# A change to a kernel

A Trainium2 kernel in raw Bass. Each change is traced through the code before it is run; then its result is given, and at the end why.

## The inputs

The reference program's inputs, by name, type and shape:

~~~text
x: float32 [8, 256, 128]
ctx_1024: float32 [8, 256, 128]
mask_BxS2_bf0: bool [8, 256]
g_xattn: float32 [2]
g_ffn: float32 [2]
L0_xattn_Wq: float32 [128, 1024]
L0_xattn_Wk: float32 [128, 1024]
L0_xattn_Wv: float32 [128, 1024]
L0_xattn_Wo: float32 [1024, 128]
L0_xattn_bo: float32 [128]
L0_ffn_W1: float32 [8, 128, 512]
L0_ffn_b1: float32 [8, 512]
L0_ffn_W2: float32 [8, 256, 128]
L0_ffn_b2: float32 [8, 128]
L0_ffn_Wr: float32 [128, 8]
L0_ffn_br: float32 [8]
L1_xattn_w1: float32 [128, 512]
L1_xattn_b1: float32 [512]
L1_xattn_w2: float32 [512, 128]
L1_xattn_b2: float32 [128]
L1_xattn_g1: float32 [128]
L1_xattn_beta1: float32 [128]
L1_xattn_g2: float32 [128]
L1_xattn_beta2: float32 [128]
L1_xattn_g3: float32 [128]
L1_xattn_beta3: float32 [128]
L1_ffn_gate_w: float32 [8, 128]
L1_ffn_w_gate: float32 [8, 128, 256]
L1_ffn_w_up: float32 [8, 128, 256]
L1_ffn_w_down: float32 [8, 256, 128]
~~~

## The kernel

This version passes the check below. Parts that the changes do not touch are left out, as marked.

~~~python
import math
import concourse.bass as bass
from concourse import mybir
from contextlib import ExitStack
f32 = mybir.dt.float32
f32r = mybir.dt.float32r
u8 = mybir.dt.uint8
ALU = mybir.AluOpType
ACT = mybir.ActivationFunctionType
AX = mybir.AxisListType
B, N, D = 8, 256, 128
HEADS, DH = 16, 64
PAIRS = HEADS // 2
INNER = HEADS * DH
E, H = 8, 256
DFF = 512
T = 128
QB = N // T
TILES = B * QB
CH = 4
CHUNKS = TILES // CH
W = CH * T
U = 2
UNITS = B // U
# ... lines 25 to 29 left out
def ds(start, size):
    return bass.ds(start, size)
def at_least(eng, sem, value):
    if isinstance(value, int) and value <= 0:
        return
    eng.wait_ge(sem, value)
def waits_alone(eng, const, *waits):
    held = [(sem, value if isinstance(value, int) else eng.to_reg(value)) for sem, value in waits]
# ... lines 38 to 40 left out
def build(nc, x, ctx_in, mask, g_xattn, g_ffn, Wq, Wk, Wv, Wo, bo, m0_W1, m0_b1, m0_W2, m0_b2, m0_Wr, m0_br,
          w1, b1, w2, b2, g1, beta1, g2, beta2, g3, beta3, m1_gate, m1_wg, m1_wu, m1_wd, out):
    stack = ExitStack()
    with stack:
        def sb(name, shape, dt=f32):
            return stack.enter_context(nc.sbuf_tensor(name, shape, dt))
        def sem(name):
            return stack.enter_context(nc.semaphore(name))
        P = [stack.enter_context(nc.psum_tensor(f"bank{i}", [128, 512], f32)) for i in range(8)]
        X = sb("X", [128, TILES * D])
# ... lines 51 to 57 left out
        ident = sb("ident", [128, 128])
# ... lines 59 to 64 left out
        RAW = sb("RAW", [128, 3 * INNER])
# ... lines 66 to 73 left out
        MASK = sb("MASK", [128, B * N], u8)
# ... lines 75 to 83 left out
        ARENA = sb("ARENA", [128, 6144])
        VB = ARENA[:, 0:2048].rearrange("p (q c) -> p q c", q=QB)
        SP = [ARENA[:, 2048 + 768 * i:2816 + 768 * i] for i in range(2)]
# ... lines 87 to 89 left out
        PT = [ARENA[:, 3584 + 384 * i:3968 + 384 * i] for i in range(2)]
        OT = ARENA[:, 4352:4608]
# ... lines 92 to 95 left out
        XTHI = sb("XTHI", [128, TILES * T], f32r)
        XTLO = sb("XTLO", [128, TILES * T], f32r)
# ... lines 98 to 101 left out
        B2S = sb("B2S", [E, D])
        WRF = sb("WRF", [128, 2 * 128])
        WRHI = sb("WRHI", [128, 2 * 128], f32r)
        WRLO = sb("WRLO", [128, 2 * 128], f32r)
        BRB = sb("BRB", [128, E])
# ... lines 107 to 114 stand in the diff
        RV = [sb(f"RV{k}", [128, CH]) for k in range(6)]
        WGT = sb("WGT", [128, CH, E])
        WSL = sb("WSL", [128, CH * E])
        WTS = sb("WTS", [E, W])
        L1W1 = sb("L1W1", [128, DFF])
        L1W2 = sb("L1W2", [128, DFF // 128, D])
        UP = ARENA[:, 0:2048]
        YS = ARENA[:, 2048:3072]
        CU = ARENA[:, 3072:4096]
        YR = ARENA[:, 4096:6144]
# ... lines 125 to 127 left out
        YT = RAW[:, 0:2048]
# ... lines 129 to 132 left out
        def s(name):
            if name not in S:
                S[name] = sem(name)
            return S[name]
# ... lines 137 to 144 left out
        for name in ("x_loaded proj_loaded wo_loaded rows_loaded bcast_loaded mask_loaded gates_loaded wr_loaded "
                     "w2_loaded l1w_loaded out_stored pool_const ident_ready rows_zero wrf_zero "
                     "stat_done aggr_done mv_done rstd_ready gate_ready cbar_sum "
                     "wt_ready wt_act wt_dve cols_ready cols_done g_ready ghi_done glo_done wvo_ready wvo_done wr_split wr_act wv_act wv_dve "
                     "xn_ready c_loaded xct_ready xchi_done xclo_done mb_ready cbar_done "
                     "neg_kept kp_ready khi_done klo_done v_ready v_done s0_ready s1_ready neg_done exp_done recip_done norm_done "
                     "ta_ready tb_ready pta_done ptb_done ot_ready ot_done acc_ready tail_chain tail_done "
# ... lines 152 to 176 left out
        bK, bV, bS0, bS1, bO, bA = P[0], P[1], P[2], P[3], P[6], P[7]
        bT = (P[4], P[5])
        def pe_proj(pe, b, hp):
# ... lines 180 to 183 left out
            for h in range(2):
                g = ds((2 * hp + h) * D, D)
# ... lines 186 to 188 left out
            if hp % 2 == 0:
                at_least(pe, s("v_done"), b * (PAIRS // 2) + hp // 2)
                cols = ds(hp * 128, 256)
                for q in range(QB):
                    t = ds(q * T, T)
                    for k, (l, r) in enumerate(((XCHI, WVHI), (XCHI, WVLO), (XCLO, WVHI))):
                        last = pe.matmul(bV[:, q * 256:(q + 1) * 256], l[:, t], r[:, cols], start=k == 0, stop=k == 2)
                last.then_inc(s("v_ready"), 1)
        def pe_scores(pe, b, hp):
# ... lines 198 to 203 left out
            q0, q1 = ds(N, T), ds(N + T, T)
# ... lines 205 to 211 left out
        def pe_transpose_probs(pe, b, hp):
# ... lines 213 to 215 left out
            for h, ready, done in ((0, "ta_ready", "pta_done"), (1, "tb_ready", "ptb_done")):
                at_least(pe, s(done), n)
                for k, c in enumerate((h * T, 2 * T + h * N, 2 * T + h * N + T)):
                    last = pe.transpose(bT[h][:, k * T:(k + 1) * T], p[:, c:c + T], ident[:, :])
# ... lines 220 to 234 left out
        def pe_uniform(pe, b):
            at_least(pe, s("tail_done"), b)
# ... lines 237 to 246 left out
        def pe_operands(pe, b):
# ... lines 248 to 250 left out
            for k in range(QB):
                pe.transpose(bK[:, k * T:(k + 1) * T], CS[:, k, :], ident[:, :])
            for k in range(QB):
                last = pe.transpose(bK[:, N + k * T:N + (k + 1) * T], XN[:, k * T:(k + 1) * T], ident[:, :])
            last.then_inc(s("xct_ready"), 1)
        def pe_attention(pe, b, first, final):
            pe_proj(pe, b, 0)
            if not first:
                pe_values(pe, b - 1, PAIRS - 2)
            for hp in range(PAIRS):
# ... lines 261 to 263 left out
                elif not final:
# ... lines 265 to 267 left out
                elif hp == 1 and not first:
# ... lines 269 to 271 left out
                elif not first:
# ... lines 273 to 277 left out
                elif not first:
                    pe_project(pe, b - 1, PAIRS - 2 + hp)
        def act_k_hi(act, b, hp):
            n = b * PAIRS + hp
            act.wait_ge(s("kp_ready"), n + 1)
            act.activation(KHI[hp % 2][:, :], bK[:, :], ACT.Copy).then_inc(s("khi_done"), 1)
        def act_v(act, b, hp):
            act.wait_ge(s("v_ready"), b * (PAIRS // 2) + hp // 2 + 1)
            act.activation(VB[:, :, hp * 128:hp * 128 + 256], bV[:, :].rearrange("p (q c) -> p q c", q=QB),
                           ACT.Copy).then_inc(s("v_done"), 1)
        def act_out(act, b, hp):
            act.wait_ge(s("ot_ready"), b * PAIRS + hp + 1)
            act.activation(OT[:, :], bO[:, 0:N], ACT.Copy).then_inc(s("ot_done"), 1)
        BLOCKS = ((0, T, 0), (T, T, 1), (2 * T, N, 2), (2 * T + N, N, 3))
        def act_operands(act, b):
            act.wait_ge(s("xct_ready"), b + 1)
            act.activation(XCHI[:, :], bK[:, :], ACT.Copy).then_inc(s("xchi_done"), 1)
        def act_attention(act, b, first, final):
            act_k_hi(act, b, 0)
            act_v(act, b, 0)
            if not first:
                act_out(act, b - 1, PAIRS - 2)
            for hp in range(PAIRS):
                n = b * PAIRS + hp
                k = hp % 2
                for c, w, i in BLOCKS:
                    if i == 2:
                        if hp < PAIRS - 1:
                            act_k_hi(act, b, hp + 1)
                        elif not final:
# ... lines 308 to 312 left out
                    elif i == 3 and hp == 1 and not first:
# ... lines 314 to 317 left out
        def dve_k_lo(dve, b, hp):
            n = b * PAIRS + hp
            dve.wait_ge(s("khi_done"), n + 1)
            dve.tensor_tensor(KLO[hp % 2][:, :], bK[:, :], KHI[hp % 2][:, :].bitcast(f32), ALU.subtract
# ... lines 322 to 327 left out
        def dve_bias(dve, b):
            x3 = X[:, ds(b * N, N)].rearrange("p (q d) -> p q d", q=QB)
            dve.tensor_tensor(x3, x3, TGBO[:, :].unsqueeze(1).to_broadcast([128, QB, D]), ALU.add
                              ).then_inc(s("tail_chain"), 1)
        def dve_tail(dve, b):
# ... lines 333 to 336 left out
            for q in range(QB):
                xq = X[:, ds(b * N + q * D, D)]
# ... lines 339 to 342 left out
            for q in range(QB):
                xq = X[:, ds(b * N + q * D, D)]
                i = dve.scalar_tensor_tensor(out=xq, in0=bA[:, N:N + D], scalar=FCOL[:, q:q + 1], in1=xq,
                                             op0=ALU.mult, op1=ALU.add)
            i.then_inc(s("tail_done"), 1)
        def dve_flags(dve, b):
            c = s("tail_chain")
            at_least(dve, s("tail_done"), b)
# ... lines 351 to 354 left out
        def dve_normalise(dve, b):
            at_least(dve, s("xct_ready"), b)
            for q in range(QB):
                i = dve.tensor_scalar(XN[:, q * D:(q + 1) * D], X[:, ds(b * N + q * D, D)],
                                      MV[:, ds(b * QB + q, 1), 0:1].rearrange("p a c -> p (a c)"),
                                      RSTD[:, ds(b * QB + q, 1)], ALU.subtract, ALU.mult)
            i.then_inc(s("xn_ready"), 1)
        def dve_operands(dve, b):
# ... lines 363 to 365 left out
            dve.tensor_tensor(XCLO[:, :], bK[:, :], XCHI[:, :].bitcast(f32), ALU.subtract).then_inc(s("xclo_done"), 1)
        def dve_attention(dve, b, first, final):
            at_least(dve, s("neg_done"), 4 * b * PAIRS)
            for lo, n, k in ((0, T, 0), (T, N, 0)):
                i = dve.scalar_tensor_tensor(out=MB[:, lo:lo + n], in0=MASK[:, ds(b * N, n)], scalar=-BIG,
# ... lines 371 to 373 left out
            for hp in range(PAIRS):
# ... lines 375 to 385 left out
                if hp == 2 and not first:
# ... lines 387 to 389 left out
                elif not final:
# ... lines 391 to 394 left out
                if hp == 1:
                    if not first:
# ... lines 397 to 406 left out
                elif not first:
                    dve_probs(dve, b - 1, PAIRS - 1)
                if hp == 3 and not first:
                    dve_stats(dve, X, (b - 1) * QB, QB, CHUNKS + b - 1, (s("tail_done"), b))
                if hp == PAIRS - 2 and not final:
                    dve_normalise(dve, b + 1)
        def pool_attention(pool, b, first):
            for hp in range(PAIRS):
# ... lines 415 to 421 left out
                w1e = ds(b * 2 * H, 2 * H)
                if hp == 4 and not first:
                    pool_rstd(pool, (b - 1) * QB, QB, CHUNKS + b - 1)
# ... lines 425 to 427 left out
                if hp == 5:
                    pool.wait_ge(s("w1hi_split"), b + 1)
                    pool.tensor_tensor(W1LO[0][:, w1e], W1RAW[:, :], W1HI[0][:, w1e].bitcast(f32), ALU.subtract
                                       ).then_inc(s("w1lo_split"), 1)
        G_START = 0
        G_ATT = G_START + CHUNKS
# ... lines 434 to 441 stand in the diff
            waits_alone(dve, s("ident_ready"), (s("aggr_done"), ONE + g), *([written] if written else []))
            for t in range(n):
                l = dve.bn_stats(STAT[:, t * 6:(t + 1) * 6], cols(t))
            l.then_inc(s("stat_done"), 1)
            waits_alone(dve, s("ident_ready"), (s("stat_done"), ONE + g + 1), (s("mv_done"), ONE + g))
# ... lines 447 to 450 left out
            dve.tensor_tensor(MV[:, ds(tile, n), :], AGGR[:, 0:n, :], EPS2[:, 0:n, :], ALU.add).then_inc(s("mv_done"), 1)
        def pool_rstd(pool, tile, n, g):
            waits_alone(pool, s("ident_ready"), (s("mv_done"), ONE + g + 1))
            pool.tensor_tensor(RSTD[:, ds(tile, n)], MV[:, ds(tile, n), 1:2].rearrange("p t c -> p (t c)"), HALF[:, 0:n],
                               ALU.pow).then_inc(s("rstd_ready"), 1)
        for m in range(2):
            for name in ("n_ready xt_ready xthi_done xtlo_done lt_ready lt_done lg_ready lg_done route exp_ready "
                         "w_ready wsl_done wt_ready wt_done b2_ready up_a up_g sil_done h_done y_ready acc_chain "
                         "chunk_done").split():
                s(f"m{m}_{name}")
# ... lines 461 to 466 stand in the diff
            for t in range(CH):
                tile = c * CH + t
                l = dve.tensor_scalar(XNS[:, t * D:(t + 1) * D], X[:, ds(tile * D, D)],
                                      MV[:, ds(tile, 1), 0:1].rearrange("p a c -> p (a c)"),
                                      RSTD[:, ds(tile, 1)], ALU.subtract, ALU.mult)
            l.then_inc(s(f"m{m}_n_ready"), 1)
        def pe_next_transposed(pe, m, c):
            pe.wait_ge(s(f"m{m}_n_ready"), c + 1)
            at_least(pe, s(f"m{m}_lg_done"), c)
# ... lines 476 to 490 stand in the diff
            cols = ds(c * W, W)
            pe.wait_ge(s(f"m{m}_xtlo_done"), c + 1)
            at_least(pe, s(f"m{m}_lt_done"), c)
# ... lines 494 to 509 stand in the diff
            full = [128, CH, E]
            step = [c * ROUTE + (0, 6, DIFF_STEP)[part]]
            def then(i):
                i.then_inc(chain, 1)
                step[0] = step[0] + 1
                dve.wait_ge(chain, step[0])
            def over(v):
                return v[:, :].unsqueeze(2).to_broadcast(full)
# ... lines 518 to 524 stand in the diff
                then(dve.tensor_reduce(RV[0][:, :], lg, AX.X, ALU.max))
                then(dve.tensor_tensor(first, lg, over(RV[0]), ALU.is_equal))
                then(dve.tensor_tensor(first, first, RANK[:, :, :], ALU.mult))
                then(dve.tensor_reduce(RV[1][:, :], first, AX.X, ALU.max))
                then(dve.tensor_tensor(first, first, over(RV[1]), ALU.is_equal))
                then(dve.scalar_tensor_tensor(out=second, in0=first, scalar=-BIG, in1=lg, op0=ALU.mult, op1=ALU.add))
            elif part == 1:
                then(dve.tensor_reduce(RV[2][:, :], second, AX.X, ALU.max))
                then(dve.tensor_tensor(second, second, over(RV[2]), ALU.is_equal))
                then(dve.tensor_tensor(second, second, RANK[:, :, :], ALU.mult))
                then(dve.tensor_reduce(RV[1][:, :], second, AX.X, ALU.max))
                then(dve.tensor_tensor(RV[3][:, :], RV[2][:, :], RV[0][:, :], ALU.subtract))
                then(dve.tensor_tensor(second, second, over(RV[1]), ALU.is_equal))
            else:
                dve.wait_ge(s(f"m{m}_exp_ready"), c + 1)
                then(dve.tensor_scalar(RV[5][:, :], RV[4][:, :], 1.0, None, ALU.add))
                then(dve.reciprocal(RV[5][:, :], RV[5][:, :]))
                then(dve.tensor_tensor(RV[4][:, :], RV[4][:, :], RV[5][:, :], ALU.mult))
                then(dve.tensor_tensor(first, first, over(RV[5]), ALU.mult))
                then(dve.tensor_tensor(second, second, over(RV[4]), ALU.mult))
                then(dve.tensor_tensor(WGT[:, :, :], first, second, ALU.add))
        def pool_second_weight(pool, m, c):
            pool.wait_ge(s(f"m{m}_route"), c * ROUTE + DIFF_STEP - 1)
            pool.tensor_tensor(RV[4][:, :], EULER[:, :], RV[3][:, :], ALU.pow).then_inc(s(f"m{m}_exp_ready"), 1)
        def dve_chunk(dve, m, c, first, final):
# ... lines 550 to 558 stand in the diff
                    dve.wait_ge(q("sil_done"), n)
                    dve.wait_ge(q("up_g"), n)
                    if m == 0:
                        l = dve.scalar_tensor_tensor(out=HT[e % 2][:, j, :], in0=P[2 * j + 1][:, :],
                                                     scalar=COLS[:, e * 4 + 2 + j:e * 4 + 3 + j], in1=SIL[j][:, :],
                                                     op0=ALU.add, op1=ALU.mult)
                    else:
# ... lines 566 to 571 stand in the diff
                    dve.wait_ge(q("route"), (c + 1) * ROUTE)
                    dve.wait_ge(q("acc_chain"), ONE + c * combs)
                    dve.tensor_copy(WSL[:, :], WGT[:, :, :].rearrange("p t e -> p (t e)")).then_inc(q("wsl_done"), 1)
                    dve.wait_ge(q("wsl_done"), c + 1)
                    if not first and m == 0:
                        dve_stats(dve, X, (c - 1) * CH, CH, G_MIX + c - 1, (q("chunk_done"), ONE + c))
                if e == 1 and m == 0:
                    dve.wait_ge(q("b2_ready"), c + 1)
                    dve.wait_ge(q("chunk_done"), ONE + c)
# ... lines 581 to 591 stand in the diff
            dve.wait_ge(q("y_ready"), c * E + e + 1)
            dve.wait_ge(q("acc_chain"), ONE + c * combs + e + (combs - E))
            if m == 1 and e == 0:
                dve.wait_ge(q("chunk_done"), ONE + c)
            y = P[4 + e % 2]
# ... lines 597 to 603 left out
                                                 op0=ALU.mult, op1=ALU.add)
            l.then_inc(q("acc_chain"), 1)
        def dve_update(dve, m, c):
            dve.wait_ge(s(f"m{m}_acc_chain"), ONE + (c + 1) * (E + 1 - m))
            xc = X[:, ds(c * W, W)]
# ... lines 609 to 618 stand in the diff
            dve_chunk(dve, m, CHUNKS - 1, False, True)
            dve_combine(dve, m, CHUNKS - 1, LAST)
            dve_update(dve, m, CHUNKS - 1)
            if m == 0:
                dve_stats(dve, X, (CHUNKS - 1) * CH, CH, G_MIX + CHUNKS - 1, (s("m0_chunk_done"), ONE + CHUNKS))
        def pe_up(pe, m, c, e):
            for j in range(2):
                pe.wait_ge(s(f"m{m}_h_done"), H0 + 2 * (c * E + e - 1) + j + 1)
                for bank, col, ready in ((P[2 * j], j, "up_a"), (P[2 * j + 1], 2 + j, "up_g")):
                    wc = slice(e * 2 * H + col * 128, e * 2 * H + (col + 1) * 128)
                    for n, (l_, r_) in enumerate(((W1HI[m], XTHI), (W1HI[m], XTLO), (W1LO[m], XTHI))):
                        l = pe.matmul(bank[:, :], l_[:, wc], r_[:, ds(c * W, W)], start=n == 0, stop=n == 2)
                    l.then_inc(s(f"m{m}_{ready}"), 1)
        def pe_down(pe, m, c, e):
            combs = E + 1 - m
            pe.wait_ge(s(f"m{m}_h_done"), H0 + 2 * (c * E + e) + 2)
            if e >= 2:
                pe.wait_ge(s(f"m{m}_acc_chain"), ONE + c * combs + combs - E + e - 1)
            elif not (isinstance(c, int) and c == 0):
                pe.wait_ge(s(f"m{m}_acc_chain"), ONE + c * combs + e - 1)
            for t in range(CH):
                for j in range(2):
                    l = pe.matmul(P[4 + e % 2][:, t * D:(t + 1) * D], HT[e % 2][:, j, t * T:(t + 1) * T],
                                  W2S[m][:, (2 * e + j) * D:(2 * e + j + 1) * D], start=j == 0, stop=j == 1)
# ... lines 643 to 649 stand in the diff
                    pe.wait_ge(q("route"), (c + 1) * ROUTE)
                    pe.wait_ge(q("lg_done"), c + 1)
                    for t in range(CH):
                        l = pe.transpose(P[6][0:E, t * T:(t + 1) * T], WGT[:, t, :], ident[:, :])
                    l.then_inc(q("wt_ready"), 1)
                if e == 0 and not first:
                    pe_down(pe, m, c - 1, LAST)
                if e == 1 and m == 0:
                    pe.wait_ge(q("wt_done"), c + 1)
# ... lines 659 to 676 stand in the diff
            pe_chunk(pe, m, CHUNKS - 1, False, True)
            pe_down(pe, m, CHUNKS - 1, LAST)
# ... lines 679 to 692 stand in the diff
                    act.wait_ge(q("up_a"), n + 1)
                    act.wait_ge(q("h_done"), H0 + n - 1)
# ... lines 695 to 702 stand in the diff
            act_chunk(act, m, CHUNKS - 1, False, True)
        for name in ("d_loaded0 d_loaded1 dy_ready dyt_ready dyt_done dgb_done ds_ready dneg_done dexp_done drcp_done dt_ready dpt_done "
                     "dav_ready dres_done dconst dh_ready dh_done dfin_chain").split():
            s(name)
        LAST_UNIT = 3 * UNITS - 1
# ... lines 708 to 710 left out
        def s_bank(n, v):
            return P[2 * (n % 2) + v]
        def t_bank(n, v):
            return P[4 + 2 * (n % 2) + v]
        def buf(a, n, width):
            return a[:, (n % 2) * width:(n % 2 + 1) * width]
        def hidden(n, m):
            return buf(UPT if m < 2 else UP, n, U * 512)[:, (m % 2) * W:(m % 2 + 1) * W]
        def decoder_loads(sp):
            for k in range(UNITS):
                if k < 2:
                    sp.wait_ge(s("m0_chunk_done"), ONE + CHUNKS)
# ... lines 723 to 726 left out
        def final_store(sp):
            for c in range(CHUNKS):
                sp.wait_ge(s("m1_chunk_done"), ONE + c + 1)
                sp.dma_start(outt[:, c * CH:(c + 1) * CH, :], X[:, c * W:(c + 1) * W].rearrange("p (t d) -> p t d", d=D)
                             ).then_inc(s("out_stored"), 16)
            sp.wait_ge(s("out_stored"), 16 * CHUNKS)
        def blocks_of(stage):
            return ((0, N), (N, N)) if stage == 1 else ((0, T), (T, N))
        def dve_unit_normalised(dve, n):
            stage, k = n // UNITS, n % UNITS
            src, group = ((X, G_MIX), (YR, G_SELF), (YR, G_CROSS))[stage]
            dve.wait_ge(s("rstd_ready"), group + k + 1)
            at_least(dve, s("dres_done"), n - 1)
            for t in range(U * QB):
                tile = k * U * QB + t
                l = dve.tensor_scalar(buf(YS, n, U * N)[:, t * D:(t + 1) * D], src[:, tile * D:(tile + 1) * D],
                                      MV[:, tile, 0:1], RSTD[:, tile:tile + 1], ALU.subtract, ALU.mult)
# ... lines 744 to 767 left out
        def dve_unit_residual(dve, n):
# ... lines 769 to 782 left out
            l.then_inc(s("dres_done"), 1)
        def dve_unit_fed(dve, n):
# ... lines 785 to 787 left out
            dve.tensor_tensor(YR[:, k * W:(k + 1) * W], t_bank(n, 0)[:, :], buf(YS, n, U * N), ALU.add
                              ).then_inc(s("dres_done"), 1)
        def dve_unit_stats(dve, n):
            stage, k = n // UNITS, n % UNITS
            dve_stats(dve, YR, k * U * QB, U * QB, (G_SELF + k, G_CROSS + k, G_FF[k])[stage], (s("dres_done"), n + 1))
        def dve_unit_final(dve, k):
            fc = s("dfin_chain")
            full = [128, U * QB, D]
            y = YR[:, k * W:(k + 1) * W]
            y3 = y.rearrange("p (t d) -> p t d", d=D)
            dve.wait_ge(s("rstd_ready"), G_FF[k] + 1)
            for t in range(k * U * QB, (k + 1) * U * QB):
                l = dve.tensor_scalar(YR[:, t * D:(t + 1) * D], YR[:, t * D:(t + 1) * D], MV[:, t, 0:1], RSTD[:, t:t + 1],
                                      ALU.subtract, ALU.mult)
            l.then_inc(fc, 1)
            dve.wait_ge(fc, 4 * k + 1)
            dve.tensor_tensor(y3, y3, BC[:, 5, :].unsqueeze(1).to_broadcast(full), ALU.mult).then_inc(fc, 1)
            dve.wait_ge(fc, 4 * k + 2)
            dve.tensor_tensor(y3, y3, BC[:, 6, :].unsqueeze(1).to_broadcast(full), ALU.add).then_inc(fc, 1)
            dve.wait_ge(fc, 4 * k + 3)
            xs = X[:, k * W:(k + 1) * W]
            dve.tensor_tensor(xs, xs, y, ALU.add).then_inc(fc, 1)
            dve_stats(dve, X, k * U * QB, U * QB, G_DEC[k], (fc, 4 * k + 4))
        def dve_decoder(dve):
# ... lines 812 to 816 left out
            for n in range(LAST_UNIT + 1):
                if n < 2 * UNITS:
                    dve_unit_max(dve, n)
                if n >= 1:
                    dve_unit_stats(dve, n - 1)
                if n < LAST_UNIT:
# ... lines 823 to 837 stand in the diff
            if stage == 1:
                pe.wait_ge(s(f"d_loaded{n % 2}"), 16 * ((n - UNITS) // 2 + 1))
            for v in range(U):
                pe.wait_ge(s("dy_ready"), U * n + v + 1)
                for k in range(QB):
                    c = v * N + k * D
                    l = pe.transpose(s_bank(n, v)[:, k * T:(k + 1) * T], buf(YS, n, U * N)[:, c:c + D], ident[:, :])
                if stage == 1:
                    for k in range(QB):
                        c = v * N + k * D
                        l = pe.transpose(s_bank(n, v)[:, N + k * T:N + (k + 1) * T], buf(CU, n, U * N)[:, c:c + D],
                                         ident[:, :])
# ... lines 850 to 859 left out
        def pe_unit_probs(pe, n):
            stage = n // UNITS
            up = buf(UP, n, U * 512)
            for v in range(U):
                pe.wait_ge(s("dexp_done"), U * QB * n + (v + 1) * QB)
                at_least(pe, s("dpt_done"), U * (n - 2) + v + 1)
                for k in range(4 if stage == 1 else 3):
                    c = v * 512 + k * T
                    l = pe.transpose(t_bank(n, v)[:, k * T:(k + 1) * T], up[:, c:c + T], ident[:, :])
# ... lines 869 to 881 left out
        def pe_unit_hidden(pe, n):
            k = n - 2 * UNITS
            pe.wait_ge(s("dyt_done"), U * (n + 1))
            for m, bank in enumerate((t_bank(n, 0), t_bank(n, 1), s_bank(n, 0), s_bank(n, 1))):
                if m == 0 and k < 2:
                    pe.wait_ge(s("dpt_done"), U * (n - 1))
                pe.matmul(bank[:, :], L1W1[:, m * 128:(m + 1) * 128], buf(YT, n, U * 512)[:, 0:W], start=True, stop=True
# ... lines 889 to 897 left out
        def pe_decoder(pe):
            pe_unit_transposed(pe, 0)
            pe_unit_scores(pe, 0)
            for n in range(LAST_UNIT + 1):
                if n < 2 * UNITS:
                    pe_unit_probs(pe, n)
                if n < LAST_UNIT:
                    pe_unit_transposed(pe, n + 1)
                if n < 2 * UNITS:
                    pe_unit_values(pe, n)
                if n + 1 < 2 * UNITS:
                    pe_unit_scores(pe, n + 1)
                elif n < LAST_UNIT:
# ... lines 911 to 916 stand in the diff
                act.wait_ge(s("dyt_ready"), U * n + v + 1)
                width = N if stage == 2 else 512
                yt = buf(YT, n, U * 512)[:, v * width:(v + 1) * width]
                if stage == 0:
                    l = act.activation(yt[:, 0:N], s_bank(n, v)[:, 0:N], ACT.Copy)
# ... lines 922 to 925 left out
                if stage == 1:
                    l = act.activation(yt[:, N:2 * N], s_bank(n, v)[:, N:2 * N], ACT.Copy)
# ... lines 928 to 938 left out
        def act_unit_probs(act, n):
            w = 512 if n >= UNITS else 3 * T
            for v in range(U):
                act.wait_ge(s("dt_ready"), U * n + v + 1)
                act.activation(buf(UPT, n, U * 512)[:, v * 512:v * 512 + w], t_bank(n, v)[:, 0:w], ACT.Copy
# ... lines 944 to 951 left out
        def act_decoder(act):
            act_unit_transposed(act, 0)
            for n in range(LAST_UNIT + 1):
                if n < 2 * UNITS:
                    act_unit_exp(act, n)
                    act_unit_probs(act, n)
                    act_unit_transposed(act, n + 1)
                else:
                    act_unit_relu(act, n, 0)
# ... lines 961 to 966 stand in the diff
                sp.dma_start(W1RAW[:, 0:H], m1_wg[e]).then_inc(s("w1raw_loaded1"), 16)
                sp.dma_start(W1RAW[:, H:2 * H], m1_wu[e]).then_inc(s("w1raw_loaded1"), 16)
        def pool_split1(pool, e):
            w1e = slice(e * 2 * H, (e + 1) * 2 * H)
            pool.wait_ge(s("w1raw_loaded1"), 32 * (e + 1))
            pool.tensor_copy(W1HI[1][:, w1e], W1RAW[:, :]).then_inc(s("w1hi_split1"), 1)
            pool.wait_ge(s("w1hi_split1"), e + 1)
            pool.tensor_tensor(W1LO[1][:, w1e], W1RAW[:, :], W1HI[1][:, w1e].bitcast(f32), ALU.subtract
                               ).then_inc(s("w1lo_split1"), 1)
        @block.sync
        def _(sp):
            for c in range(CHUNKS):
                sp.dma_start(X[:, c * W:(c + 1) * W].rearrange("p (t d) -> p t d", d=D),
                             xt[:, c * CH:(c + 1) * CH, :]).then_inc(s("x_loaded"), 16)
            for k, w in enumerate((Wq, Wk, Wv)):
                sp.dma_start(RAW[:, k * INNER:(k + 1) * INNER], w).then_inc(s("proj_loaded"), 16)
# ... lines 983 to 989 left out
            def attention_loads(b):
                at_least(sp, s("xct_ready"), b)
                sp.dma_start(CS[:, :, :], ctxt[:, ds(b * QB, QB), :]).then_inc(s("c_loaded"), 16)
                at_least(sp, s("w1lo_split"), b)
                sp.dma_start(W1RAW[:, :], m0_W1.rearrange("e d h -> d e h")[:, ds(b, 1), :].rearrange("d e h -> d (e h)")
                             ).then_inc(s("w1raw_loaded"), 16)
            attention_loads(0)
            with sp.Fori(1, B) as b:
# ... lines 998 to 1002 left out
        def _(pool):
            pool.memset(ident[:, :], 0.0).then_inc(s("pool_const"), 1)
# ... lines 1005 to 1016 left out
            pool.affine_select(out=ident[:, :], in_=ident[:, :], compare_op=ALU.not_equal, fill=1.0, base=0,
                               pattern=[[-1, 128]], channel_multiplier=1).then_inc(s("ident_ready"), 1)
            pool.affine_select(out=TRI[:, 0:T], in_=TRI[:, 0:T], compare_op=ALU.is_ge, fill=-BIG, base=0,
                               pattern=[[-1, T]], channel_multiplier=1)
            pool.affine_select(out=TRI[:, T:3 * T], in_=TRI[:, T:3 * T], compare_op=ALU.is_ge, fill=-BIG, base=T,
                               pattern=[[-1, N]], channel_multiplier=1).then_inc(s("ident_ready"), 1)
            with pool.Fori(0, CHUNKS) as c:
                pool_rstd(pool, c * CH, CH, G_START + c)
# ... lines 1025 to 1032 stand in the diff
                    pool_rstd(pool, (c - 1) * CH, CH, G_MIX + c - 1)
                if c < CHUNKS - 1:
                    pool_second_weight(pool, 0, c + 1)
                for e in range(c * E // CHUNKS, (c + 1) * E // CHUNKS):
                    pool_split1(pool, e)
# ... lines 1038 to 1045 stand in the diff
            act_loads(act)
            act.wait_ge(s("gates_loaded"), 32)
            act.activation(GATE[:, :], GATE[:, :], ACT.Tanh).then_inc(s("gate_ready"), 1)
            for g in (0, 2, 4):
                act.wait_ge(s("wt_ready"), g + 1)
                act.activation(WT[:, g * 512:(g + 1) * 512], P[g][:, :], ACT.Copy).then_inc(s("wt_act"), 1)
            act.activation(WVHI[:, :], RAW[:, 2 * INNER:3 * INNER], ACT.Copy).then_inc(s("wv_act"), 1)
            for k in range(4):
                act.wait_ge(s("g_ready"), k + 1)
                dst = GHI[:, :].rearrange("p (h d) -> p h d", d=D)[:, 8 * (k // 2) + k % 2:8 * (k // 2) + 8:2, :]
                act.activation(dst, P[k][:, :].rearrange("p (h d) -> p h d", d=D), ACT.Copy, scale=DH ** -0.5
                               ).then_inc(s("ghi_done"), 1)
            act.wait_ge(s("cols_done"), 2)
            act.activation(WRHI[:, :], WRF[:, :], ACT.Copy).then_inc(s("wr_act"), 1)
            act_operands(act, 0)
            act_attention(act, 0, True, False)
            with act.Fori(1, B - 1) as b:
# ... lines 1063 to 1068 stand in the diff
            act_mixture(act, 1)
        @block.vector
        def _(dve):
            open_counts(dve)
            dve.wait_ge(s("x_loaded"), 16 * CHUNKS)
            dve.wait_ge(s("pool_const"), 3)
            dve.wait_ge(s("ident_ready"), 2)
            with dve.Fori(0, CHUNKS) as c:
                dve_stats(dve, X, c * CH, CH, G_START + c)
            for g in (1, 3, 5):
                dve.wait_ge(s("wt_ready"), g + 1)
                dve.tensor_copy(WT[:, g * 512:(g + 1) * 512], P[g][:, :]).then_inc(s("wt_dve"), 1)
            dve.wait_ge(s("wv_act"), 1)
            dve.tensor_tensor(WVLO[:, :], RAW[:, 2 * INNER:3 * INNER], WVHI[:, :].bitcast(f32), ALU.subtract
                              ).then_inc(s("wv_dve"), 1)
            for k in range(4):
                dve.wait_ge(s("ghi_done"), k + 1)
                sel = (slice(None), slice(8 * (k // 2) + k % 2, 8 * (k // 2) + 8, 2), slice(None))
                dve.scalar_tensor_tensor(out=GLO[:, :].rearrange("p (h d) -> p h d", d=D)[sel],
                                         in0=P[k][:, :].rearrange("p (h d) -> p h d", d=D), scalar=DH ** -0.5,
                                         in1=GHI[:, :].bitcast(f32).rearrange("p (h d) -> p h d", d=D)[sel],
                                         op0=ALU.mult, op1=ALU.subtract).then_inc(s("glo_done"), 1)
            dve.wait_ge(s("wvo_ready"), 1)
            dve.tensor_scalar(WVO[:, :], P[4][:, 0:D], 1.0 / N, None, ALU.mult).then_inc(s("wvo_done"), 1)
            dve.wait_ge(s("cols_ready"), 1)
            dve.tensor_copy(COLS[:, :], P[6][:, 0:128]).then_inc(s("cols_done"), 1)
# ... lines 1095 to 1098 left out
            dve.tensor_tensor(WRLO[:, :], WRF[:, :], WRHI[:, :].bitcast(f32), ALU.subtract).then_inc(s("wr_split"), 1)
            dve.wait_ge(s("bcast_loaded"), BCASTS)
            dve.wait_ge(s("gate_ready"), 1)
            dve.tensor_scalar(TGBO[:, :], BC[:, 0, :], GATE[:, 0:1], None, ALU.mult).then_inc(s("wr_split"), 1)
            dve.wait_ge(s("wr_split"), 2)
            dve.wait_ge(s("mask_loaded"), 16)
            dve.wait_ge(s("rstd_ready"), G_ATT)
            dve_normalise(dve, 0)
            dve_operands(dve, 0)
            dve_attention(dve, 0, True, False)
# ... lines 1109 to 1117 stand in the diff
            dve_mixture(dve, 1)
        @block.tensor
        def _(pe):
            pe.wait_ge(s("ident_ready"), 1)
            pe.wait_ge(s("proj_loaded"), 48)
            for g in range(6):
                for k in range(4):
                    c = g * 512 + k * 128
                    l = pe.transpose(P[g][:, k * 128:(k + 1) * 128], RAW[:, c:c + 128], ident[:, :])
                l.then_inc(s("wt_ready"), 1)
            pe.wait_ge(s("rows_loaded"), 7 * 16)
            pe.transpose(P[6][:, 0:128], ROWS[:, :], ident[:, :]).then_inc(s("cols_ready"), 1)
            pe.wait_ge(s("wt_act"), 3)
            pe.wait_ge(s("wt_dve"), 3)
            for k in range(4):
                r = (k % 2) * DH
                for j in range(4):
                    c = (4 * (k // 2) + j) * 128
                    l = pe.matmul(P[k][:, j * D:(j + 1) * D], WT[r:r + DH, INNER + c:INNER + c + 128],
# ... lines 1137 to 1139 left out
            for c in range(PAIRS):
                l = pe.matmul(P[4][:, 0:D], WT[:, 2 * INNER + c * 128:2 * INNER + (c + 1) * 128], WOS[:, c, :],
# ... lines 1142 to 1145 left out
            pe.wait_ge(s("wvo_done"), 1)
            pe.wait_ge(s("cols_done"), 1)
            pe_operands(pe, 0)
            pe_attention(pe, 0, True, False)
            with pe.Fori(1, B - 1) as b:
# ... lines 1151 to 1169 stand in the diff
         'L0_xattn_Wo', 'L0_xattn_bo', 'L0_ffn_W1', 'L0_ffn_b1', 'L0_ffn_W2', 'L0_ffn_b2', 'L0_ffn_Wr', 'L0_ffn_br',
         'L1_xattn_w1', 'L1_xattn_b1', 'L1_xattn_w2', 'L1_xattn_b2', 'L1_xattn_g1', 'L1_xattn_beta1', 'L1_xattn_g2',
         'L1_xattn_beta2', 'L1_xattn_g3', 'L1_xattn_beta3', 'L1_ffn_gate_w', 'L1_ffn_w_gate', 'L1_ffn_w_up',
         'L1_ffn_w_down']
def kernel(**inputs):
# ... lines 1175 to 1184 left out
    out = nc.dram_tensor("out_x", (B, N, D), f32, kind="ExternalOutput").ap()
# ... lines 1186 to 1188 left out
~~~

## The check

Each version is built for the chip and then run in the instruction-level simulator with its race detector on. The run must end, and the outputs must be finite and agree with the reference within bounds. A version can fail by a data race, a semaphore race, a deadlock, NaN or inf, wrong values, a read of memory that it has not written, or a refusal by the build. The simulator fills memory that was never written with NaN and refuses most reads of bytes that still belong to an earlier tile. The race detector takes semaphore waits and drains, with what follows from them, as order. Queue order serves between TensorE's matmuls and transposes, except in the row-tile case below; on another engine it does not order a compute instruction's write after an earlier compute instruction's read, whatever the distance. It also counts as data races, when nothing orders them, two engines on one PSUM bank and 32-partition quadrant, reads included; two matmuls from different row tiles of one tiling mode into one bank and quadrant; and two Pool instructions in which different Q7 cores both read or both write the same 16 partitions, the cores being counted from each operand's start partition. A wait on an engine's compute instruction covers its earlier compute instructions. Most reads of SBUF or PSUM bytes last written under another tensor's name are refused, padding included.

## Change 1, to the kernel above

~~~diff
--- before.py
+++ after.py
@@ -107,8 +107,8 @@
         HT = [ARENA[:, 1024 * k:1024 * (k + 1)].rearrange("p (j t) -> p j t", j=2) for k in range(2)]
         SIL = [ARENA[:, 2048 + W * j:2048 + W * (j + 1)] for j in range(2)]
         ACC = ARENA[:, 3072:3584]
-        XNS = ARENA[:, 3584:3584 + W]
-        LTS = ARENA[:, 4608:4608 + W]
+        XNS = RAW[:, 2048:2048 + W]
+        LTS = RAW[:, 2048 + W:2048 + 2 * W]
         LG = sb("LG", [128, CH, E])
         RANK = sb("RANK", [128, CH, E])
         RT = [sb(f"RT{k}", [128, CH, E]) for k in range(2)]
@@ -434,8 +434,8 @@
         G_MIX = G_ATT + B
         G_SELF = G_MIX + CHUNKS
         G_CROSS = G_SELF + UNITS
-        G_FF = [G_CROSS + UNITS + k for k in (0, 1, 3, 5)]
-        G_DEC = [G_CROSS + UNITS + k for k in (2, 4, 6, 7)]
+        G_FF = [G_CROSS + UNITS + k for k in (0, 1, 3, 4)]
+        G_DEC = [G_CROSS + UNITS + k for k in (2, 5, 6, 7)]
         G_END = G_CROSS + 3 * UNITS
         def dve_stats(dve, src, tile, n, g, written=None):
             cols = lambda t: src[:, ds((tile + t) * D, D)]
@@ -461,6 +461,10 @@
         ROUTE = 18
         DIFF_STEP = 12
         LAST = E - 1
+        def next_banks(c):
+            return (P[0], P[1]) if isinstance(c, int) and c == 0 else (P[6], P[7])
+        def lag(m, c):
+            return 2 if m == 1 and isinstance(c, int) and c == 0 else 0
         def dve_next_normalised(dve, m, c, groups):
             dve.wait_ge(s("rstd_ready"), groups)
             at_least(dve, s(f"m{m}_xt_ready"), c)
@@ -476,15 +480,15 @@
             if m == 0:
                 at_least(pe, s(f"m{m}_wt_done"), c)
             for t in range(CH):
-                l = pe.transpose(P[6][:, t * T:(t + 1) * T], XNS[:, t * D:(t + 1) * D], ident[:, :])
+                l = pe.transpose(next_banks(c)[0][:, t * T:(t + 1) * T], XNS[:, t * D:(t + 1) * D], ident[:, :])
             l.then_inc(s(f"m{m}_xt_ready"), 1)
         def act_next_hi(act, m, c):
             act.wait_ge(s(f"m{m}_xt_ready"), c + 1)
-            act.activation(XTHI[:, ds(c * W, W)], P[6][:, :], ACT.Copy).then_inc(s(f"m{m}_xthi_done"), 1)
+            act.activation(XTHI[:, ds(c * W, W)], next_banks(c)[0][:, :], ACT.Copy).then_inc(s(f"m{m}_xthi_done"), 1)
         def dve_next_lo(dve, m, c):
             cols = ds(c * W, W)
             dve.wait_ge(s(f"m{m}_xthi_done"), c + 1)
-            dve.tensor_tensor(XTLO[:, cols], P[6][:, :], XTHI[:, cols].bitcast(f32), ALU.subtract
+            dve.tensor_tensor(XTLO[:, cols], next_banks(c)[0][:, :], XTHI[:, cols].bitcast(f32), ALU.subtract
                               ).then_inc(s(f"m{m}_xtlo_done"), 1)
         def pe_next_logits(pe, m, c):
             wr = slice(m * 128, (m + 1) * 128)
@@ -494,16 +498,16 @@
             if m == 0 and not (isinstance(c, int) and c == 0):
                 pe.wait_ge(s(f"m{m}_acc_chain"), ONE + (c - 1) * (E + 1) + 1)
             for n, (l_, r_) in enumerate(((WRHI, XTHI), (WRHI, XTLO), (WRLO, XTHI))):
-                l = pe.matmul(P[7][:, :], l_[:, wr], r_[:, cols], start=n == 0, stop=n == 2)
+                l = pe.matmul(next_banks(c)[1][:, :], l_[:, wr], r_[:, cols], start=n == 0, stop=n == 2)
             l.then_inc(s(f"m{m}_lt_ready"), 1)
         def act_next_logits(act, m, c):
             act.wait_ge(s(f"m{m}_lt_ready"), c + 1)
             at_least(act, s(f"m{m}_lg_ready"), c)
-            act.activation(LTS[:, :], P[7][:, :], ACT.Copy).then_inc(s(f"m{m}_lt_done"), 1)
+            act.activation(LTS[:, :], next_banks(c)[1][:, :], ACT.Copy).then_inc(s(f"m{m}_lt_done"), 1)
         def pe_next_logits_back(pe, m, c):
             pe.wait_ge(s(f"m{m}_lt_done"), c + 1)
             for t in range(CH):
-                l = pe.transpose(P[6][:, t * T:(t + 1) * T], LTS[:, t * T:(t + 1) * T], ident[:, :])
+                l = pe.transpose(next_banks(c)[0][:, t * T:(t + 1) * T], LTS[:, t * T:(t + 1) * T], ident[:, :])
             l.then_inc(s(f"m{m}_lg_ready"), 1)
         def dve_next_route(dve, m, c, part):
             chain = s(f"m{m}_route")
@@ -518,7 +522,7 @@
             lg, first, second = LG[:, :, :], RT[0][:, :, :], RT[1][:, :, :]
             if part == 0:
                 dve.wait_ge(s(f"m{m}_lg_ready"), c + 1)
-                src = P[6][:, :].rearrange("p (t c) -> p t c", c=128)[:, :, 0:E]
+                src = next_banks(c)[0][:, :].rearrange("p (t c) -> p t c", c=128)[:, :, 0:E]
                 bias = BRB[:, :] if m == 0 else ZERO[:, 0:E]
                 dve.tensor_tensor(lg, src, bias.unsqueeze(1).to_broadcast(full), ALU.add).then_inc(s(f"m{m}_lg_done"), 1)
                 dve.wait_ge(s(f"m{m}_lg_done"), c + 1)
@@ -550,9 +554,9 @@
             q = lambda name: s(f"m{m}_{name}")
             combs = E + 1 - m
             steps = c * E
-            nxt = c + 1
+            nxt, z = c + 1, lag(m, c)
             for e in range(E):
-                if e == 3 and not final:
+                if e == 3 + z and not final:
                     dve_next_lo(dve, m, nxt)
                 for j in range(2):
                     n = 2 * (steps + e) + j + 1
@@ -566,6 +570,10 @@
                         l = dve.tensor_tensor(HT[e % 2][:, j, :], P[2 * j + 1][:, :], SIL[j][:, :], ALU.mult)
                     l.then_inc(q("h_done"), 1)
                 if e == 0:
+                    if first and m == 1:
+                        dve_unit_stats(dve, LAST_UNIT)
+                        for part in range(3):
+                            dve_next_route(dve, m, 0, part)
                     if not first:
                         dve_combine(dve, m, c - 1, LAST)
                         dve_update(dve, m, c - 1)
@@ -581,11 +589,14 @@
                     dve.tensor_copy(ACC[:, :], P[7][:, :]).then_inc(q("acc_chain"), 1)
                 if e >= 1:
                     dve_combine(dve, m, c, e - 1)
+                if first and m == 1 and e in (2, 4, 5):
+                    dve_unit_final(dve, {2: 1, 4: 2, 5: 3}[e])
                 if not final:
-                    if e == 1:
-                        dve_next_normalised(dve, m, nxt, G_MIX if m == 0 else G_END)
-                    if e in (5, 6, 7):
-                        dve_next_route(dve, m, nxt, e - 5)
+                    if e == 1 + z:
+                        dve_next_normalised(dve, m, nxt, G_MIX if m == 0 else G_DEC[1] + 1 if first else G_END)
+                    for part in range(3):
+                        if e == min(5 + part + z, LAST):
+                            dve_next_route(dve, m, nxt, part)
         def dve_combine(dve, m, c, e):
             q = lambda name: s(f"m{m}_{name}")
             combs = E + 1 - m
@@ -609,10 +620,6 @@
             dve.scalar_tensor_tensor(out=xc, in0=ACC[:, :], scalar=GATE[:, 2 + m:3 + m], in1=xc,
                                      op0=ALU.mult, op1=ALU.add).then_inc(s(f"m{m}_chunk_done"), 1)
         def dve_mixture(dve, m):
-            dve_next_normalised(dve, m, 0, G_ATT + 2 if m == 0 else G_DEC[0] + 1)
-            dve_next_lo(dve, m, 0)
-            for part in range(3):
-                dve_next_route(dve, m, 0, part)
             dve_chunk(dve, m, 0, True, False)
             with dve.Fori(1, CHUNKS - 1) as c:
                 dve_chunk(dve, m, c, False, False)
@@ -643,7 +650,7 @@
             l.then_inc(s(f"m{m}_y_ready"), 1)
         def pe_chunk(pe, m, c, first, final):
             q = lambda name: s(f"m{m}_{name}")
-            nxt = c + 1
+            nxt, z = c + 1, lag(m, c)
             for e in range(E):
                 pe_up(pe, m, c, e)
                 if e == 0 and m == 0:
@@ -659,18 +666,16 @@
                     for t in range(CH):
                         l = pe.matmul(P[7][:, t * D:(t + 1) * D], WTS[:, t * T:(t + 1) * T], B2S[:, :], start=True, stop=True)
                     l.then_inc(q("b2_ready"), 1)
-                if e == 2 and not final:
+                if e == 2 + z and not final:
                     pe_next_transposed(pe, m, nxt)
                 if e >= 1:
                     pe_down(pe, m, c, e - 1)
-                if e == 3 and not final:
+                if e == 3 + z and not final:
                     pe_next_logits(pe, m, nxt)
-                if e == 4 and not final:
+                if e == 4 + z and not final:
                     pe_next_logits_back(pe, m, nxt)
         def pe_mixture(pe, m):
-            pe_next_transposed(pe, m, 0)
-            pe_next_logits(pe, m, 0)
-            pe_next_logits_back(pe, m, 0)
+            pe.wait_ge(s(f"m{m}_lg_done"), 1)
             pe_chunk(pe, m, 0, True, False)
             with pe.Fori(1, CHUNKS - 1) as c:
                 pe_chunk(pe, m, c, False, False)
@@ -679,14 +684,15 @@
             pe.wait_ge(s(f"m{m}_chunk_done"), ONE + CHUNKS)
         def act_chunk(act, m, c, first, final):
             q = lambda name: s(f"m{m}_{name}")
+            z = lag(m, c)
             for e in range(E):
                 if e == 1 and m == 0:
                     act.wait_ge(q("wt_ready"), c + 1)
                     at_least(act, q("b2_ready"), c)
                     act.activation(WTS[:, :], P[6][0:E, :], ACT.Copy).then_inc(q("wt_done"), 1)
-                if e == 3 and not final:
+                if e == 3 + z and not final:
                     act_next_hi(act, m, c + 1)
-                if e == 4 and not final:
+                if e == 4 + z and not final:
                     act_next_logits(act, m, c + 1)
                 for j in range(2):
                     n = 2 * (c * E + e) + j
@@ -695,8 +701,6 @@
                     bias = COLS[:, e * 4 + j:e * 4 + j + 1] if m == 0 else 0.0
                     act.activation(SIL[j][:, :], P[2 * j][:, :], ACT.Silu, bias=bias).then_inc(q("sil_done"), 1)
         def act_mixture(act, m):
-            act_next_hi(act, m, 0)
-            act_next_logits(act, m, 0)
             act_chunk(act, m, 0, True, False)
             with act.Fori(1, CHUNKS - 1) as c:
                 act_chunk(act, m, c, False, False)
@@ -823,15 +827,15 @@
                     dve_unit_normalised(dve, n + 1)
                     if n + 1 >= UNITS:
                         dve_unit_affine(dve, n + 1)
-                if n >= 2 * UNITS + 2:
-                    dve_unit_final(dve, n - 2 * UNITS - 2)
+                if n == 2 * UNITS + 2:
+                    dve_unit_final(dve, 0)
+                if n == LAST_UNIT:
+                    dve_next_normalised(dve, 1, 0, G_DEC[0] + 1)
                 if n < 2 * UNITS:
                     dve_unit_residual(dve, n)
                 else:
                     dve_unit_fed(dve, n)
-            dve_unit_stats(dve, LAST_UNIT)
-            dve_unit_final(dve, UNITS - 2)
-            dve_unit_final(dve, UNITS - 1)
+            dve_next_lo(dve, 1, 0)
         def pe_unit_transposed(pe, n):
             stage = n // UNITS
             at_least(pe, s("dres_done"), n - 1)
@@ -911,6 +915,10 @@
                     pe_unit_hidden(pe, n + 1)
                 if n >= 2 * UNITS:
                     pe_unit_down(pe, n)
+            pe.wait_ge(s("dres_done"), LAST_UNIT)
+            pe_next_transposed(pe, 1, 0)
+            pe_next_logits(pe, 1, 0)
+            pe_next_logits_back(pe, 1, 0)
         def act_unit_transposed(act, n):
             stage = n // UNITS
             for v in range(U):
@@ -961,6 +969,9 @@
                     if n < LAST_UNIT:
                         act_unit_transposed(act, n + 1)
                     act_unit_relu(act, n, 1)
+            act_next_hi(act, 1, 0)
+            act_next_logits(act, 1, 0)
+            act.wait_ge(s("dres_done"), LAST_UNIT + 1)
         def split1_loads(sp):
             for e in range(E):
                 sp.wait_ge(s("w1lo_split"), E) if e == 0 else sp.wait_ge(s("w1lo_split1"), e)
@@ -1025,8 +1036,8 @@
             pool_attention(pool, 0, True)
             with pool.Fori(1, B) as b:
                 pool_attention(pool, b, False)
+            pool_second_weight(pool, 0, 0)
             pool_rstd(pool, (B - 1) * QB, QB, G_ATT + B - 1)
-            pool_second_weight(pool, 0, 0)
             pool.wait_ge(s("acc_ready"), B)
             for c in range(CHUNKS):
                 if c >= 1:
@@ -1038,8 +1049,10 @@
             pool_rstd(pool, (CHUNKS - 1) * CH, CH, G_MIX + CHUNKS - 1)
             units = [(G_SELF + k, k) for k in range(UNITS)] + [(G_CROSS + k, k) for k in range(UNITS)]
             for g, k in units + sorted([(G_FF[k], k) for k in range(UNITS)] + [(G_DEC[k], k) for k in range(UNITS)]):
+                if g == G_DEC[1]:
+                    pool_second_weight(pool, 1, 0)
                 pool_rstd(pool, k * U * QB, U * QB, g)
-            for c in range(CHUNKS):
+            for c in range(1, CHUNKS):
                 pool_second_weight(pool, 1, c)
         @block.scalar
         def _(act):
@@ -1063,6 +1076,8 @@
                 act_attention(act, b, False, False)
             act_attention(act, B - 1, False, True)
             act_out(act, B - 1, PAIRS - 2)
+            act_next_hi(act, 0, 0)
+            act_next_logits(act, 0, 0)
             act_out(act, B - 1, PAIRS - 1)
             act_mixture(act, 0)
             act_decoder(act)
@@ -1109,9 +1124,14 @@
             with dve.Fori(1, B - 1) as b:
                 dve_attention(dve, b, False, False)
             dve_attention(dve, B - 1, False, True)
+            dve_next_normalised(dve, 0, 0, G_ATT + 2)
             dve_probs(dve, B - 1, PAIRS - 1)
+            dve_next_lo(dve, 0, 0)
             dve_bias(dve, B - 1)
+            dve_next_route(dve, 0, 0, 0)
+            dve_next_route(dve, 0, 0, 1)
             dve_tail(dve, B - 1)
+            dve_next_route(dve, 0, 0, 2)
             dve_stats(dve, X, (B - 1) * QB, QB, G_ATT + B - 1, (s("tail_done"), B))
             dve_mixture(dve, 0)
             dve_decoder(dve)
@@ -1151,19 +1171,20 @@
                 pe_attention(pe, b, False, False)
             pe_attention(pe, B - 1, False, True)
             pe_values(pe, B - 1, PAIRS - 2)
+            pe.wait_ge(s("wr_split"), 2)
+            pe_next_transposed(pe, 0, 0)
             pe_transpose_probs(pe, B - 1, PAIRS - 1)
             pe_project(pe, B - 1, PAIRS - 2)
+            pe_next_logits(pe, 0, 0)
             pe_values(pe, B - 1, PAIRS - 1)
+            pe_next_logits_back(pe, 0, 0)
             pe_project(pe, B - 1, PAIRS - 1)
-            pe.wait_ge(s("tail_done"), B)
-            pe.wait_ge(s("wr_split"), 2)
             pe.wait_ge(s("w1lo_split"), E)
             pe.wait_ge(s("w2_loaded"), 32)
             pe.wait_ge(s("bcast_loaded"), BCASTS)
             pe_mixture(pe, 0)
             pe.wait_ge(s("l1w_loaded"), 32)
             pe_decoder(pe)
-            pe.wait_ge(s("dres_done"), 3 * UNITS)
             pe.wait_ge(s("w1lo_split1"), E)
             pe_mixture(pe, 1)
 _ARGS = ['x', 'ctx_1024', 'mask_BxS2_bf0', 'g_xattn', 'g_ffn', 'L0_xattn_Wq', 'L0_xattn_Wk', 'L0_xattn_Wv',
~~~

### Trace

1. Hunks in diff order.
 - XNS and LTS move from ARENA to RAW columns 2048:2560 and 2560:3072.
 - G_FF becomes (0,1,3,4) and G_DEC becomes (2,5,6,7) over the same base.
 - `next_banks(c)` gives P[0],P[1] for the literal c == 0 and P[6],P[7] otherwise. `lag` gives 2 for m == 1, c == 0.
 - The next-chunk helpers on PE, ACT and DVE use `next_banks`.
 - `dve_chunk`: lagged steps. At e == 0 with first and m == 1 it gains `dve_unit_stats(LAST_UNIT)` and the three route parts of chunk 0. At e 2, 4, 5 it gains `dve_unit_final` 1, 2, 3.
 - `dve_mixture`, `pe_mixture` and `act_mixture` lose their chunk-0 prologues. `pe_mixture` gains `pe.wait_ge(s(f"m{m}_lg_done"), 1)`.
 - `pe_chunk` and `act_chunk`: lagged steps.
 - `dve_decoder`, `pe_decoder` and `act_decoder` gain parts of the m = 1 prologue.
 - Pool: the second weights move, and the m = 1 loop starts at 1.
 - The attention tail on ACT, DVE and PE interleaves the m = 0 prologue. PE loses its `tail_done` wait and its `dres_done` 12 wait.

2. Do XNS and LTS fit in RAW? RAW is 3 * 1024 = 3072 columns, YT takes 0:2048, and 2048 + 2 * 512 = 3072. The early readers of 2048:3072 are the WT transposes, WVHI and WVLO. WVLO is on DVE itself after `wv_act`, and DVE has waited for `wt_ready` up to 6. `rstd_ready`, `wv_dve` and the whole attention come before the new writer. Lines 125-127 may place other names and are left out. On the printed lines it fits.

3. Does the group numbering match the order of the stats? DVE: n = 9 gives FF0 (offset 0). n = 10 gives FF1 (1), then final(0) gives DEC0 (2). n = 11 gives FF2 (3). In the chunk, e = 0 gives FF3 (4), then finals 1, 2, 3 give 5, 6, 7. Pool sorts to the same sequence 0..7. G_END = G_CROSS + 12 is the last group + 1. The numbering agrees.

4. m = 0 prologue: does the bank reuse collide? `pe_next_transposed(pe, 0, 0)` writes P[0] = bK. Its last readers are KHI on ACT and KLO on DVE. DVE issues `dve_next_normalised(dve, 0, 0, G_ATT + 2)` after `dve_attention(B-1)`, and PE waits on its `n_ready`, which covers DVE's earlier KLO; KLO itself waited on `khi_done`. P[1] = bV is last read by ACT's `act_v` for hp 6; `act_next_hi` on ACT comes after it, and logits reach P[1] only after `xtlo_done`, which follows `xthi_done`. Both banks are ordered.

5. m = 0 prologue: can the queues block one another?
 - PE: transposed(0,0), transpose_probs(7), project(6), logits, values(7), logits_back, project(7).
 - ACT: act_out(6), next_hi, next_logits, act_out(7).
 - DVE: normalise, probs(7), next_lo, bias, route 0, route 1, tail, route 2.
 - PE's logits need `xtlo_done`; next_lo needs probs(7), fed by PE's transpose_probs issued earlier, and next_hi.
 - Route 0 needs logits_back, which needs ACT's next_logits. Route 2 needs `exp_ready` from `pool_second_weight(pool, 0, 0)`, now ahead of the last `pool_rstd`, whose stats come later on DVE.
 - PE's wait for `m0_lg_done` >= 1 is met by route 0, which sits before `dve_mixture(dve, 0)`.
 No cycle shows here.

6. m = 1 prologue. PE at the end of `pe_decoder` waits `dres_done` >= 11, then transposes XNS into P[0] after `m1_n_ready` 1. DVE issues the normalise at n == 11, before fed(11), after final(0) has set off DEC0. Pool reaches DEC0 after FF1 without needing anything later. ACT then does next_hi (`m1_xthi_done` 1), and DVE does `dve_next_lo(dve, 1, 0)` (`m1_xtlo_done` 1). PE issues logits into P[1], ACT copies LTS, and PE issues logits_back into P[0] with `m1_lg_ready` 1. All of this proceeds.

7. ACT then waits `dres_done` >= 12. That counter rises once per unit over n = 0..11, and fed(11) comes before next_lo on DVE. The wait is met, and it guards the silu writes to SIL against fed(11)'s read of YS slot 1 (ARENA 2560:3072).

8. Next on PE: `w1lo_split1` >= 8, then `pe_mixture(pe, 1)`. Its first line is now `pe.wait_ge(s(f"m{m}_lg_done"), 1)`, that is `m1_lg_done` >= 1. Who increments it? The only printed increment is in `dve_next_route` part 0: `dve.tensor_tensor(lg, src, ...).then_inc(s(f"m{m}_lg_done"), 1)`. Could `open_counts` have raised it? The same function follows with `dve.wait_ge(s(f"m{m}_lg_done"), c + 1)`, and `at_least(pe, ..., c)` carries no ONE, whereas opened counters are waited on with ONE or H0. So it stands at 0 until route part 0 of m = 1.

9. Where does DVE issue that part? `dve_mixture(dve, 1)` no longer holds the routes, and `dve_decoder` ends with `dve_next_lo(dve, 1, 0)`. The call is in `dve_chunk(dve, 1, 0, True, False)`, under `if e == 0: if first and m == 1:`. That block stands at the level of `for j in range(2):` and after it. So on the DVE queue the e = 0 trips j = 0 and 1 come first. With steps = 0, e = 0, j = 0, n = 1: `dve.wait_ge(q("sil_done"), n)` needs `m1_sil_done` >= 1 and `dve.wait_ge(q("up_g"), n)` needs `m1_up_g` >= 1.

10. Who raises those? `m1_up_g` is raised by `pe_up(pe, 1, 0, 0)`, the first call of `pe_chunk`, behind PE's wait on `m1_lg_done`. `m1_sil_done` is raised by ACT's Silu, which waits `act.wait_ge(q("up_a"), n + 1)`, that is `m1_up_a` >= 1, again from `pe_up`. So PE waits for DVE's route, DVE waits for PE's up-projection and ACT's silu, and ACT waits for PE. Each engine waits in queue order, so none passes its wait.

11. Could some other instruction break the ring? Pool is at FF3's rstd, waiting for stats that `dve_unit_stats(dve, LAST_UNIT)` would issue in the same e == 0 block; it is stuck too and raises none of the three. SP's `final_store` waits on `m1_chunk_done`. Nothing printed increments `m1_lg_done`, `m1_up_a` or `m1_up_g` elsewhere. For m = 0 the same PE wait was satisfied, because there the routes run before the chunk; only m = 1 closes the ring.

12. Remaining places, briefly. HT overlays UP (ARENA 0:2048); its first write waits on `up_g`, which is behind `pe_unit_down(11)` on PE. YR at 4096:6144 meets neither ACC (3072:3584) nor HT. `dve_next_normalised` for chunk 1 at e == 3 follows final(1) at e == 2.

13. Weighing: the early part shows no race on the printed lines. The ring of steps 8 to 10 is certain on every schedule, because it follows from queue order and three waits. It is met at the start of the second mixture. The forecast is that the kernel stops there with PE, ACT, DVE and Pool all waiting.

Verdict before the run: it deadlocks (chance of passing: 3 in 100).

### Result

The version deadlocked.

~~~text
DeadlockException: Deadlock detected!
simulate(): machine quiescent with 7 timeline(s) still parked — deadlock:
  Core 0: DVE waits for ACT, ACT waits for PE, PE waits for DVE.
  The program has branches, so an instruction said to be still to come may never run.
  Core 0: DVE is stuck at I-3663 (EventSemaphore, just before kernel.py:570): m1_sil_done (Sem208) is 0 and must be >= 1. ACT I-1384 (Activation, kernel.py:702) would add 1, but comes 2 instructions after I-1383, where ACT is stuck; 47 more instructions would add to it.
  Core 0: ACT is stuck at I-1383 (EventSemaphore, just before kernel.py:702): m1_up_a (Sem206) is 0 and must be >= 1. PE I-6685 (Matmult, kernel.py:637) would add 1, but comes 3 instructions after I-6682, where PE is stuck; 47 more instructions would add to it.
  Core 0: PE is stuck at I-6682 (EventSemaphore, just before kernel.py:637): m1_lg_done (Sem198) is 0 and must be >= 1. DVE I-3686 (TensorTensor, kernel.py:527) would add 1, but comes 16 instructions after I-3663, where DVE is stuck; 2 more instructions would add to it.
  Core 0: SP is stuck at I-120 (DMACopy, kernel.py:734): m1_chunk_done (Sem212) is 1 and must be >= 2. DVE I-3986 (TensorScalarPtr, kernel.py:620) would add 1, but comes 200 instructions after I-3663, where DVE is stuck; 2 more instructions would add to it.
  Core 0: PL is stuck at I-441 (TensorTensor, kernel.py:454): mv_done (Sem117) is 29 and must be >= 30. DVE I-3684 (TensorTensor, kernel.py:451) would add 1, but comes 15 instructions after I-3663, where DVE is stuck; 3 more instructions would add to it.
~~~

## Trying a fix

Steps 8 to 10 found this ring: PE at I-6682 needs m1_lg_done 1, DVE at I-3663 needs m1_sil_done 1, and ACT at I-1383 needs m1_up_a 1. PE's wait protects P[0], so while the prologue stays in P[0] a repair must supply route part 0 before the first h trip; parts 1 and 2 can stay.

~~~diff
--- before.py
+++ after.py
@@ -573,5 +573,5 @@
                     if first and m == 1:
                         dve_unit_stats(dve, LAST_UNIT)
-                        for part in range(3):
+                        for part in range(1, 3):
                             dve_next_route(dve, m, 0, part)
                     if not first:
@@ -837,4 +837,5 @@
                     dve_unit_fed(dve, n)
             dve_next_lo(dve, 1, 0)
+            dve_next_route(dve, 1, 0, 0)
         def pe_unit_transposed(pe, n):
             stage = n // UNITS
~~~

Part 0 needs only m1_lg_ready 1, which follows next_lo through PE's logits, ACT's LTS copy and logits_back. Its read of P[0] then raises m1_lg_done and releases pe_up. Parts 1 and 2 keep chain counts 6 to 18, and Pool gets the FF3 stats before the second weight. The new risk is a fault in the lagged second mixture, which the ring hid; its printed waits appear consistent. Chance of passing: 87 in 100.

The patched version passed the check.

The run confirms that moving route part 0 ahead of `dve_chunk` breaks the ring, and that the lagged second mixture ends with right values in the simulator; the patched version was not run on a chip. The patch cures the fault. It changes one order: DVE's stats of the last unit and its first h trips now stand behind part 0 in its queue. With the up-projection writing P[0], which part 0 reads, those trips could not have come before part 0 in any case. Parts 1 and 2 stay where the change put them.

## Why change 1 failed

A wait can be met only if the instruction that raises its counter does not stand, in its engine's queue, behind a wait that needs, directly or through other engines, work queued after the first wait on the waiting engine. The rule follows from in-order queues, each stopping at an unmet wait. Before the change `dve_mixture` issued the whole route before `dve_chunk`, and the prologue used P[6] and P[7], which `pe_up` does not write. A chip would hang too (not run): the other instructions that raise the three counters come later in the same three queues.

The trace in hindsight. The forecast was right, and by the real cause; steps 8 to 10 decided it and hold. Recounted: FF3 = 24 + 4 = 28, so with `ONE` = 1 Pool needs 30, as the message prints; step 11 placed Pool and SP correctly.

Step 8 inferred that the left-out `open_counts` leaves `m1_lg_done` at 0; the message settles it. The run reached the second mixture, so the m = 0 interleaving of step 5 does not block. Steps 2 and 4 rested partly on left-out lines. The patched version keeps the buffers and the m = 0 banks they discuss, and it passed.

To carry over. When a prologue is moved inside a loop body on one engine, check whether another engine still waits for that prologue before issuing the work the loop body itself waits for. If the wait protects a shared PSUM bank, check which write really needs it, and which part of the prologue reads the bank.
